# A change to a kernel

A Trainium2 kernel in raw Bass. Each change is traced through the code before it is run; then its result is given, and at the end why.

## The inputs

From the reference program:

~~~python
kernel_name = 'mk_cond_seq_d4_seqx_r4_5aba22'
~~~

The reference program's inputs, by name, type and shape:

~~~text
x: float32 [8, 256, 256]
cond_1024: float32 [8, 256]
L0_cond_W_ada: float32 [256, 1536]
L0_cond_b_ada: float32 [1536]
L0_cond_Wq: float32 [256, 256]
L0_cond_bq: float32 [256]
L0_cond_Wk: float32 [256, 256]
L0_cond_bk: float32 [256]
L0_cond_Wv: float32 [256, 256]
L0_cond_bv: float32 [256]
L0_cond_Wo: float32 [256, 256]
L0_cond_bo: float32 [256]
L0_cond_W1: float32 [256, 1024]
L0_cond_b1: float32 [1024]
L0_cond_W2: float32 [1024, 256]
L0_cond_b2: float32 [256]
L1_cond_Wqkv: float32 [256, 768]
L1_cond_Wproj: float32 [256, 256]
L1_cond_bproj: float32 [256]
L1_cond_W1: float32 [256, 1024]
L1_cond_b1: float32 [1024]
L1_cond_W2: float32 [1024, 256]
L1_cond_b2: float32 [256]
L1_cond_g1: float32 [256]
L1_cond_be1: float32 [256]
L1_cond_g2: float32 [256]
L1_cond_be2: float32 [256]
L1_cond_Wada: float32 [256, 1536]
L1_cond_bada: float32 [1536]
L2_cond_ln_g: float32 [256]
L2_cond_ln_b: float32 [256]
L2_cond_Wg: float32 [256, 256]
L2_cond_bg: float32 [256]
L2_cond_Wb: float32 [256, 256]
L2_cond_bb: float32 [256]
L2_cond_Wqkv: float32 [768, 256]
L2_cond_bqkv: float32 [768]
L2_cond_Wp: float32 [256, 256]
L2_cond_bp: float32 [256]
L2_cond_W1: float32 [1024, 256]
L2_cond_b1: float32 [1024]
L2_cond_W2: float32 [256, 1024]
L2_cond_b2: float32 [256]
L3_cond_Wqkv: float32 [256, 768]
L3_cond_bqkv: float32 [768]
L3_cond_Wproj: float32 [256, 256]
L3_cond_bproj: float32 [256]
L3_cond_W1: float32 [256, 1024]
L3_cond_b1: float32 [1024]
L3_cond_W2: float32 [1024, 256]
L3_cond_b2: float32 [256]
L3_cond_Wt: float32 [256, 1536]
L3_cond_bt: float32 [1536]
L3_cond_g1: float32 [256]
L3_cond_be1: float32 [256]
L3_cond_g2: float32 [256]
L3_cond_be2: float32 [256]
~~~

## The kernel

This version passes the check below. Parts that the changes do not touch are left out, as marked.

~~~python
from contextlib import ExitStack
import numpy as np
import concourse.bass as bass
from concourse import mybir
P = 128
B, N, D, H, FF = 8, 256, 256, 16, 1024
HD = D // H
T = N // P
KT = D // P
FT = FF // P
PAIRS = H // 2
LAYERS = 4
STEPS = LAYERS * B
HAS_MLP = (True, True, False, True)
CAUSAL = (False, True, False, False)
QKV_BIAS = (True, False, True, True)
SCORE_SCALE = (HD ** -0.5, HD ** -0.5, 1.0, HD ** -0.5)
MOD_STEP = (0, B, 2 * B + 1)
EPS = 1e-5
MASKED = -1e30
KB = 3 * 2 * HD
KM = KB + 2
# ... lines 23 to 25 left out
ALU = mybir.AluOpType
ACT = mybir.ActivationFunctionType
AX = mybir.AxisListType
VECS = {}
# ... lines 30 to 37 left out
NVEC = sum(c for _, c in VECS.values())
O_QKV, O_O = 0, KT * 3 * D
O_1 = O_O + KT * D
O_2 = O_1 + KT * FF
WCOLS = O_2 + FT * D
ADA = 6 * D
NROW = 5
NPAR = 4
class Step:
    def __init__(self, off, reg=None):
        self.off, self.reg = off, reg
        self.layer, self.par = off // B, off % 2
    def back(self, n):
        return Step(self.off - n, self.reg)
    def ahead(self, n):
        return Step(self.off + n, self.reg)
    @property
    def exists(self):
        return self.reg is not None or 0 <= self.off < STEPS
    @property
    def seq(self):
        b = self.off % B
        return b if self.reg is None else self.reg + b
    @property
    def wrapped_seq(self):
        return self.seq if self.reg is None else (self.reg + self.off % B) % B
    def _value(self, first, per, c):
        value = first * per + c
        if self.reg is None:
            return value
        assert value > 0
        return self.reg * per + value
    def count(self, per, c):
        return self._value(self.off, per, c)
    def mlp(self, per, c):
        return self._value(self.off - (B if self.layer > 2 else 0), per, c)
def cond_seq_blocks(nc, x, cond_t, vecs, rows, ada, weights, out):
    par_dram = nc.dram_tensor("par_dram", (LAYERS, B, NPAR, D), F32).ap()
    qk_dram = nc.dram_tensor("qk_dram", (2, 4, KT, P, N), F32).ap()
    with ExitStack() as ctx:
        def sb(name, shape, dt=F32):
            return ctx.enter_context(nc.sbuf_tensor(name, shape, dt))
        def sb_at(name, shape, offset):
            return nc.alloc_sbuf_tensor_at(name, shape, F32, offset=offset)
        def sem(name):
            return ctx.enter_context(nc.semaphore(name))
# ... lines 84 to 89 left out
        xn2 = sb("xn2", [P, T, D])
        ht2_lo = sb_at("ht2_lo", [P, KT, N], xn2_at)
        x_sb = sb("x_sb", [P, B, T, D])
# ... lines 93 to 102 left out
        par_sb = [sb(f"par_sb{i}", [P, NPAR, D]) for i in range(2)]
# ... lines 104 to 119 left out
        hid = sb("hid", [P, FT, N])
        xg = [sb(f"xg{i}", [P, T, D]) for i in range(2)]
        ht2_raw = xn2
        x1 = xg[0]
        prod = sb("prod", [P, T, D])
# ... lines 125 to 136 left out
        dense = [ctx.enter_context(nc.psum_tensor(f"dense{i}", [P, 512], F32)) for i in range(2)]
        s_bank = [ctx.enter_context(nc.psum_tensor(f"s_bank{i}", [P, 512], F32)) for i in range(2)]
        st_bank = [ctx.enter_context(nc.psum_tensor(f"st_bank{i}", [P, 512], F32)) for i in range(2)]
        o_bank = [ctx.enter_context(nc.psum_tensor(f"o_bank{i}", [P, 512], F32)) for i in range(2)]
# ... lines 141 to 154 left out
        ln2_stats, ln2_mv, ln2_veps, ln2_rstd, xn2_done = (
            sem(n) for n in ("ln2_stats", "ln2_mv", "ln2_veps", "ln2_rstd", "xn2_done"))
# ... lines 157 to 161 left out
            sem(n) for n in ("s_ps", "s_max", "max_hi", "max_lo", "max_ps", "max_sb", "max_ld"))
        st_ps, p_sb, o_ps, o_copy, ot_ps, rec_sb, ao_sb = (
            sem(n) for n in ("st_ps", "p_sb", "o_ps", "o_copy", "ot_ps", "rec_sb", "ao_sb"))
        aot_ps, aot_sb, proj_ps, prod1, xg1, x1_done = (
            sem(n) for n in ("aot_ps", "aot_sb", "proj_ps", "prod1", "xg1", "x1_done"))
        mod1_now, mod2_now = sem("mod1_now"), sem("mod2_now")
        ht2_ps, ht2_raw_sb, ht2_hi_sb, ht2_sb, w1_ps, gelu_sb, w2_ps, prod2, xg2, x2_done = (
            sem(n) for n in ("ht2_ps", "ht2_raw_sb", "ht2_hi_sb", "ht2_sb", "w1_ps", "gelu_sb", "w2_ps", "prod2", "xg2", "x2_done"))
        out_st = sem("out_st")
        def col(l, name, i):
            c = VECS[l, name][0] + i
            return vec[:, c:c + 1]
        def w_qkv(l, kt, c0, c1):
            return w_sb[l % 2][:, O_QKV + kt * 3 * D + c0:O_QKV + kt * 3 * D + c1]
        def w_o(l, kt):
            return w_sb[l % 2][:, O_O + kt * D:O_O + (kt + 1) * D]
        def w_1(l, parts, kt, j):
            return parts[l % 2][:, kt, j * P:(j + 1) * P].bitcast(F32R)
        def w_2(l, j):
            return w_sb[l % 2][:, O_2 + j * D:O_2 + (j + 1) * D]
        def wait(eng, s, value):
            if not isinstance(value, int) or value > 0:
                eng.wait_ge(s, value)
        def inputs_of(a):
            return a.exists and (a.reg is not None or a.off > 1)
        def modulation_of(g):
            return MOD_STEP.index(g.off) + 1 if g.reg is None and g.off in MOD_STEP else None
        def modulations_before(g):
            return 1 + sum(m < g.off for m in MOD_STEP)
        def run_steps(eng, step, after=None):
            def single(g):
                step(g)
                if after:
                    after(g)
            for l in range(LAYERS):
                first = 3
                for b in range(first):
                    single(Step(l * B + b))
                with eng.Fori(0, B - 1 - first, 2) as r:
                    r = nc.s_assert_within(r, 0, B - 3 - first, skip_runtime_bounds_check_because="the loop's last value")
                    step(Step(l * B + first, r))
                    step(Step(l * B + first + 1, r))
                single(Step(l * B + B - 1))
        def max_rows(eng, g, half):
            wait(eng, max_sb, g.count(2, half + 1))
            h0 = half * H // 2
            for part in range(2):
                dst = q_stack[g.par][KB + part:KB + part + 1, h0:h0 + H // 2, :]
                src = max_t[half][part * H // 2:(part + 1) * H // 2, :]
                eng.dma_start(dst, src).then_inc(max_ld, 16)
        def cols_bank(l, norm):
            return s_bank[norm] if l == 0 else dense[0]
        def split3(ap):
            return ap.rearrange("p (a n) -> p a n", a=2)
        block = ctx.enter_context(nc.Block())
        @block.sync
        def _(sp):
            def load_weights(l, c0, c1, loaded):
                sp.dma_start(w_sb[l % 2][:, c0:c1], weights[l][:, c0:c1]).then_inc(loaded[l], 16)
            sp.dma_start(cond_sb[:], cond_t).then_inc(cond_ld, 16)
            sp.dma_start(x_sb[:, 0], x[0].rearrange("(t p) d -> p t d", p=P)).then_inc(x_ld[0], 16)
            sp.dma_start(ada_sb[:, :, 0:2 * D], ada[0][:, :, 0:2 * D]).then_inc(ada_first_ld, 16)
            sp.dma_start(vec[:], vecs).then_inc(vec_ld, 16)
            sp.dma_start(ada_sb[:, :, 2 * D:ADA], ada[0][:, :, 2 * D:ADA]).then_inc(ada_ld, 16)
            sp.dma_start(x_sb[:, 1], x[1].rearrange("(t p) d -> p t d", p=P)).then_inc(x_ld[1], 16)
            load_weights(0, 0, O_O, wqkv_ld)
            sp.dma_start(row_in[:], rows[0].partition_broadcast(B)).then_inc(row_ld, 16)
# ... lines 229 to 232 left out
            def store_rows(l):
                sp.wait_ge(mod_done, l + 1)
                sp.dma_start(par_dram[l], row_out[:]).then_inc(par_st, 16)
            def next_modulation(l):
                if l < LAYERS:
                    sp.wait_ge(mod_done, l)
                    n = 1 if l == 2 else 3
                    sp.dma_start(ada_sb[:, :, 0:n * 2 * D], ada[l]).then_inc(ada_ld, 16)
                    sp.dma_start(row_in[:], rows[l].partition_broadcast(B)).then_inc(row_ld, 16)
            def spill(a):
                for part, tile, ready in ((0, q_hi, q_hi_sb), (1, q_lo, q_lo_sb), (2, k_hi, k_hi_sb), (3, k_lo, k_lo_sb)):
                    wait(sp, ready, a.count(1, 1))
                    dst = qk_dram[a.par, part].rearrange("t p n -> p t n")
                    sp.dma_start(dst, tile[:]).then_inc(q_spill if part < 2 else k_spill, 16)
            def rows_of(a, part):
                return qk_dram[a.par, part].rearrange("t (j r) n -> r (t j) n", j=4)
# ... lines 249 to 259 left out
            def step(g):
                a, c, done = g.ahead(1), g.back(1), g.back(2)
                mlp = c.exists and HAS_MLP[c.layer]
                if inputs_of(a):
                    spill(a)
                    stack(a)
                if g.reg is None:
                    wait(sp, x2_done, done.count(1, 1))
                sp.wait_ge(par_st, 16 * (g.layer + 1))
                src = par_dram[g.layer].rearrange("b r d -> b (r d)")[bass.ds(g.seq, 1) if g.reg is not None else slice(g.seq, g.seq + 1)]
                sp.dma_start(par_sb[g.par][:].rearrange("p r d -> p (r d)"),
                             src.rearrange("b n -> (b n)").partition_broadcast(P)).then_inc(par_ld, 16)
                if done.exists and done.layer == LAYERS - 1:
                    store(done)
                if mlp:
                    max_rows(sp, g, 1)
                if a.exists and HAS_MLP[g.layer]:
                    max_rows(sp, a, 0)
            def store(c):
                b = c.seq
                if c.reg is None:
                    sp.dma_start(out[b].rearrange("(t p) d -> p t d", p=P), x_sb[:, b]).then_inc(out_st, 16)
                else:
                    dst = out[bass.ds(b, 1)].rearrange("b (t p) d -> p (b t) d", p=P)
                    sp.dma_start(dst, x_sb[:, bass.ds(b, 1)].rearrange("p b t d -> p (b t) d")).then_inc(out_st, 16)
            def after(g):
                l, last_layer = g.layer, g.layer == LAYERS - 1
                if g.off == l * B:
                    wait(sp, x2_done, g.back(1).count(1, 1))
                    if HAS_MLP[l] and l > 0:
                        load_weights(l, O_2, WCOLS, w2_ld)
# ... lines 291 to 299 left out
            sp.wait_ge(kv_filled, 4)
            stack(Step(0))
            store_rows(0)
            spill(Step(1))
            sp.wait_ge(stack_ld, 144)
            stack(Step(1))
            sp.wait_ge(max_ld, 32)
            next_modulation(1)
            run_steps(sp, step, after)
            for i in (Step(STEPS - 2), Step(STEPS - 1)):
                sp.wait_ge(x2_done, i.count(1, 1))
                store(i)
            sp.wait_ge(out_st, 16 * B)
        @block.gpsimd
        def _(pool):
            nc.gpsimd.memset(ident[:], 0.0).then_inc(cleared, 1)
            nc.gpsimd.memset(ident_b[:], 0.0).then_inc(cleared, 1)
            nc.gpsimd.memset(mask_q[:], 0.0).then_inc(cleared, 1)
            nc.gpsimd.memset(mask_k[:], 0.0).then_inc(cleared, 1)
            nc.gpsimd.memset(eps_c[:], EPS).then_inc(consts, 1)
            nc.gpsimd.memset(half_c[:], -0.5).then_inc(consts, 1)
            pool.wait_ge(cleared, 4)
            for m in (ident, ident_b):
                nc.gpsimd.affine_select(out=m[:], in_=m[:], compare_op=ALU.not_equal, fill=1.0, base=0,
# ... lines 324 to 326 left out
            nc.gpsimd.affine_select(out=mask_k[:], in_=mask_k[:], compare_op=ALU.is_ge, fill=MASKED, base=0,
                                    pattern=[[0, 2], [1, P]], channel_multiplier=-1).then_inc(consts, 1)
            pool.wait_ge(consts, 2)
            def fill_stack(i):
                nc.gpsimd.memset(q_stack[i][:], 0.0).then_inc(q_filled, 1)
            def power(i, which, mv_s, veps_s, rstd_s):
                wait(pool, mv_s, i.count(1, 1))
                nc.gpsimd.tensor_tensor(veps[:, which, :], mv[:, which, :, 1], eps_c[:], ALU.add).then_inc(veps_s, 1)
                wait(pool, veps_s, i.count(1, 1))
                nc.gpsimd.tensor_tensor(rstd[:, which, :], veps[:, which, :], half_c[:], ALU.pow).then_inc(rstd_s, 1)
            def addend(c, which, s):
                if which:
                    src = x1[:]
                else:
                    src = (x_sb[:, bass.ds(c.seq, 1)] if c.reg is not None else x_sb[:, c.seq:c.seq + 1])[:, 0]
                row = 2 * which + 1
                nc.gpsimd.tensor_tensor(xg[which][:], src, par_sb[c.par][:, row:row + 1, :].to_broadcast([P, T, D]),
                                        ALU.add).then_inc(s, 1)
            def pick(i, norm, s):
                m = mod[:, i.layer, norm]
                src = m[:, :, :, bass.ds(i.seq, 1)] if i.reg is not None else m[:, :, :, i.seq:i.seq + 1]
                nc.gpsimd.tensor_copy(mod_now[:, norm], src).then_inc(s, 1)
            def split_w1(l):
# ... lines 350 to 353 left out
                for i in range(FT // 2):
# ... lines 355 to 357 left out
                    nc.gpsimd.tensor_copy(hi.bitcast(F32R), raw).then_inc(w1_hi_sb, 1)
                    pool.wait_ge(w1_hi_sb, before * FT // 2 + i + 1)
                    nc.gpsimd.tensor_tensor(lo.bitcast(F32R), raw, hi, ALU.subtract).then_inc(w1_split, 1)
            def step(g):
                c, a, n = g.back(1), g.ahead(1), g.ahead(2)
                if inputs_of(a):
                    pool.wait_ge(mod_cols, 2 * (a.layer + 1))
                    if g.reg is None:
                        wait(pool, ht1_sb, a.count(1, 0))
                    pick(a, 0, mod1_now)
                if c.exists:
                    power(c, 1, ln2_mv, ln2_veps, ln2_rstd)
                    if c.layer != 2:
                        pick(c, 1, mod2_now)
                    addend(c, 1, xg2)
                    if g.reg is None and g.off % B == 1 and g.layer > 0 and HAS_MLP[g.layer]:
                        split_w1(g.layer)
                wait(pool, par_ld, g.count(16, 16))
                if n.exists:
                    power(n, 0, ln1_mv, ln1_veps, ln1_rstd)
                else:
                    wait(pool, xg2, c.count(1, 1))
                    wait(pool, xn2_done, c.count(1, 1))
                addend(g, 0, xg1)
            power(Step(0), 0, ln1_mv, ln1_veps, ln1_rstd)
            pool.wait_ge(mod_cols, 1)
            pick(Step(0), 0, mod1_now)
            power(Step(1), 0, ln1_mv, ln1_veps, ln1_rstd)
            pool.wait_ge(ht1_sb, 1)
            pick(Step(1), 0, mod1_now)
            fill_stack(0)
            fill_stack(1)
            split_w1(0)
            run_steps(pool, step)
            last = Step(STEPS - 1)
            power(last, 1, ln2_mv, ln2_veps, ln2_rstd)
            pick(last, 1, mod2_now)
            addend(last, 1, xg2)
        @block.scalar
        def _(act):
            act.wait_ge(cond_ld, 16)
            nc.scalar.activation(silu_t[:], cond_sb[:], ACT.Exp, scale=-1.0).then_inc(silu_exp, 1)
            def hi_part(a, which, ps, bank, dst, done, spilled):
                wait(act, spilled, a.count(32, 0))
                wait(act, ps, a.count(1, 1))
                src = split3(dense[bank][:])
                if QKV_BIAS[a.layer]:
# ... lines 405 to 410 left out
            def query_hi(a):
                hi_part(a, "bq", q_ps, 0, q_hi, q_hi_sb, q_spill)
            def key_hi(a):
                hi_part(a, "bk", k_ps, 1, k_hi, k_hi_sb, k_spill)
            def value_copy(a):
                wait(act, v_ps, a.count(1, 1))
                wait(act, o_ps, a.count(4, 4 - 2 * 4))
                if a.off < 2:
                    act.wait_ge(kv_filled, 4)
                src = o_bank[1][:].rearrange("p (t h d) -> p t h d", t=T, h=H)
                nc.scalar.activation(v_aug[a.par][:, :, :, 0:HD], src, ACT.Copy).then_inc(v_sb, 1)
            def modulate(i, norm, bank, ready, v, dst, done):
                wait(act, ready, v)
                src = split3(bank[:])
                m = mod_now[:, norm]
                for t in range(KT):
                    ins = nc.scalar.activation(dst[:, t], src[:, t], ACT.Identity, scale=m[:, 0, t], bias=m[:, 1, t])
                ins.then_inc(done, 1)
            def modulate1(a):
                wait(act, v_ps, a.count(1, 0))
                wait(act, mod1_now, a.count(1, 1))
                modulate(a, 0, o_bank[1], ht1_ps, a.count(1, 1), ht1, ht1_sb)
            def modulate2(c):
                wait(act, mod2_now, c.mlp(1, 1))
                modulate(c, 1, dense[0], ht2_ps, c.mlp(1, 1), ht2_raw, ht2_raw_sb)
            def ao_transposed(c):
                l = c.layer
                wait(act, aot_ps, c.count(1, 1))
                wait(act, proj_ps, c.count(1, 0))
                src = split3(o_bank[0][:])
                for t in range(KT):
                    dst = ao_t[:, t]
                    if l == 1:
                        ins = nc.scalar.activation(dst, src[:, t], ACT.Identity)
                    elif l == 2:
                        ins = nc.scalar.activation(dst, src[:, t], ACT.Identity, scale=D ** -0.5, bias=bv_scaled[:, t:t + 1])
                    else:
                        ins = nc.scalar.activation(dst, src[:, t], ACT.Identity, bias=col(l, "bv", t))
                ins.then_inc(aot_sb, 1)
            def bring_table(func):
                nc.scalar.activation(table_out[:], eps_c[:, 0:1], func)
            def gelus(c):
                l = c.layer
                for i in range(FT // 2):
                    if i == 0:
                        wait(act, w2_ps, c.mlp(1, 0))
                    wait(act, w1_ps, c.mlp(4, i + 1))
                    src = split3(dense[(i + 1) % 2][:])
                    for k in range(2):
                        ins = nc.scalar.activation(hid[:, 2 * i + k], src[:, k], ACT.Gelu, bias=col(l, "b1", 2 * i + k))
                    ins.then_inc(gelu_sb, 1)
            def exps(g, *pairs):
                l = g.layer
                for p in pairs:
                    if p % 2 == 0:
                        wait(act, o_ps, g.count(4, p // 2 - 1) if p >= 4 else g.count(4, p // 2 + 3 - 4))
                    for kt in range(T):
                        wait(act, st_ps, g.count(16, 2 * p + kt + 1))
                        q0 = P if CAUSAL[l] and kt else 0
                        src = split3(st_bank[kt][:])[:, :, q0:N]
                        nc.scalar.activation(probs[p % 4][:, kt, :, q0:N], src, ACT.Exp,
                                             scale=SCORE_SCALE[l]).then_inc(p_sb, 1)
            def step(g):
                c, a = g.back(1), g.ahead(1)
                inputs, mlp = inputs_of(a), c.exists and HAS_MLP[c.layer]
                if inputs:
                    modulate1(a)
                if mlp:
                    exps(g, 0)
                    if inputs:
                        query_hi(a)
                    exps(g, 1)
                    if inputs:
                        key_hi(a)
                else:
                    max_rows(act, g, 0)
                    if inputs:
                        query_hi(a)
                        key_hi(a)
                    exps(g, 0, 1)
                exps(g, 2, 3)
                if mlp:
                    modulate2(c)
                if inputs:
                    value_copy(a)
                if mlp:
                    bring_table(ACT.Gelu)
                    gelus(c)
                    bring_table(ACT.Exp)
                else:
                    max_rows(act, g, 1)
                exps(g, 4, 5, 6, 7)
                ao_transposed(g)
            act.wait_ge(consts, 1)
            act.wait_ge(vec_ld, 16)
            nc.scalar.activation(bv_scaled[:], vec[:, VECS[2, "bv"][0]:VECS[2, "bv"][0] + KT], ACT.Copy,
                                 scale=D ** -0.5).then_inc(silu_exp, 1)
            act.wait_ge(silu_exp, 2)
            for first in (Step(0), Step(1)):
                modulate1(first)
                query_hi(first)
                key_hi(first)
                value_copy(first)
            run_steps(act, step)
            modulate2(Step(STEPS - 1))
            gelus(Step(STEPS - 1))
        @block.vector
        def _(dve):
            def fill_stack(i):
                nc.vector.memset(k_stack[i][:], 1.0).then_inc(kv_filled, 1)
                nc.vector.memset(v_aug[i][:], 1.0).then_inc(kv_filled, 1)
            fill_stack(0)
            dve.wait_ge(silu_exp, 1)
            nc.vector.tensor_scalar(silu_t[:], silu_t[:], 1.0, None, ALU.add).then_inc(silu_chain, 1)
            dve.wait_ge(silu_chain, 1)
            nc.vector.reciprocal(silu_t[:], silu_t[:]).then_inc(silu_chain, 1)
            dve.wait_ge(silu_chain, 2)
            nc.vector.tensor_tensor(silu_sb[:], cond_sb[:], silu_t[:], ALU.mult).then_inc(silu_done, 1)
            chained = [0]
            def link(ins):
                chained[0] += 1
                ins.then_inc(mod_chain, 1)
                dve.wait_ge(mod_chain, chained[0])
# ... lines 534 to 540 left out
                    def vec_of(name):
                        c = VECS[l, name][0]
                        return vec[:, c:c + KT].unsqueeze(2).to_broadcast([P, KT, B])
# ... lines 544 to 550 left out
                    def vec_of(name, per_norm, i):
                        c = VECS[l, name][0]
                        v = vec[:, c:c + 2 * per_norm * KT].rearrange("p (n s t) -> p n s t", n=2, s=per_norm)
                        return v[:, n0:n1, i].unsqueeze(3).to_broadcast([P, n1 - n0, KT, B])
                    shift, scale = (cols.rearrange("p (n s t) b -> p n s t b", n=2, s=2)[:, n0:n1, i] for i in range(2))
                    fac, add = (mod[:, l, n0:n1, i] for i in range(2))
                    def scale_plus_one():
                        for n in range(n1 - n0):
                            ins = stt(fac[:, n], scale[:, n], 1.0, vec_of("ada", 3, 1)[:, n], ALU.add, ALU.add)
                        return ins
# ... lines 561 to 593 left out
            def x_of(i):
                return x_sb[:, bass.ds(i.wrapped_seq, 1)][:, 0] if i.reg is not None else x_sb[:, i.seq]
            def norm_stats(src, which, s):
                for t in range(T):
                    ins = nc.vector.bn_stats(stats[:, which, t], src[:, t])
                ins.then_inc(s, 1)
            def norm_mv(which, s):
                for t in range(T):
                    ins = nc.vector.bn_aggr(mv[:, which, t], stats[:, which, t])
                ins.then_inc(s, 1)
            def normalize(i, src, which, rstd_s, dst, s):
                wait(dve, rstd_s, i.count(1, 1))
                for t in range(T):
                    ins = nc.vector.tensor_scalar(dst[:, t], src[:, t], mv[:, which, t, 0:1], rstd[:, which, t:t + 1],
                                                  ALU.subtract, ALU.mult)
                ins.then_inc(s, 1)
            def ln1_a(i):
                if i.layer == 0:
                    for q in range(3):
                        if q <= min(i.off, 2):
                            dve.wait_ge(x_ld[q], 32 if q == 2 else 16)
                norm_stats(x_of(i), 0, ln1_stats)
            def ln1_c(i):
                wait(dve, ht1_ps, i.count(1, 0))
                normalize(i, x_of(i), 0, ln1_rstd, xn1, xn1_done)
            def score_max(g, j):
                p, qt = j // 2, j % 2
                wait(dve, s_ps, g.count(16, j + 1))
                bank = s_bank[(j + (j >= 8)) % 2]
                k1 = P if CAUSAL[g.layer] and qt == 0 else N
                nc.vector.tensor_reduce(neg_max[:, qt, 2 * p:2 * p + 2], split3(bank[:])[:, :, 0:k1], AX.X, ALU.max,
                                        negate=True).then_inc(s_max, 1)
            def max_split(g, half):
                h0 = half * H // 2
                hi = max_parts[:, half, :, 0]
                lo = max_parts[:, half, :, 1]
                src = neg_max[:, :, h0:h0 + H // 2]
                wait(dve, max_ps, g.count(2, half + 1 - 2))
                wait(dve, s_max, g.count(16, 8 * half + 8))
                nc.vector.tensor_copy(hi.bitcast(F32R), src).then_inc(max_hi, 1)
                wait(dve, max_hi, g.count(2, half + 1))
                nc.vector.tensor_tensor(lo.bitcast(F32R), src, hi, ALU.subtract).then_inc(max_lo, 1)
            def max_copy(g, half):
                wait(dve, max_ps, g.count(2, half + 1))
                wait(dve, max_ld, g.count(64, 32 * half + 32 - 64))
                nc.vector.tensor_copy(max_t[half][:], s_bank[half % 2][0:H, 0:N]).then_inc(max_sb, 1)
# ... lines 640 to 651 left out
            def times_gate(c, src, row, s):
                for t in range(T):
                    ins = nc.vector.tensor_tensor(prod[:, t], src[:, t], par_sb[c.par][:, row], ALU.mult)
                ins.then_inc(s, 1)
            def residual(c, dst, src, which, ready, s):
                wait(dve, ready, c.count(1, 1))
                nc.vector.tensor_tensor(dst, src, xg[which][:], ALU.add).then_inc(s, 1)
            def first_residual(c):
                wait(dve, proj_ps, c.count(1, 1))
                wait(dve, par_ld, c.count(16, 16))
                wait(dve, x2_done, c.count(1, 0))
                if c.layer == 2:
                    residual(c, x1[:], split3(o_bank[0][:]), 0, xg1, x1_done)
                else:
                    times_gate(c, split3(o_bank[0][:]), 0, prod1)
                    wait(dve, prod1, c.mlp(1, 1))
                    residual(c, x1[:], prod[:], 0, xg1, x1_done)
            def second_residual(c):
                if c.layer == 2:
                    wait(dve, xn2_done, c.count(1, 1))
                    times_gate(c, xn2, 2, prod2)
                else:
                    wait(dve, w2_ps, c.mlp(1, 1))
                    times_gate(c, split3(dense[1][:]), 2, prod2)
                wait(dve, prod2, c.count(1, 1))
                residual(c, x_of(c), prod[:], 1, xg2, x2_done)
            def out_copy(g, q):
                wait(dve, o_ps, g.count(4, q + 1))
                wait(dve, ot_ps, g.count(4, q + 1 - 2))
                nc.vector.tensor_copy(o_sb[q % 2][:], o_bank[q % 2][:, 0:N]).then_inc(o_copy, 1)
            def out_norm(g, q):
                wait(dve, ot_ps, g.count(4, q + 1))
                o4 = o_bank[q % 2][:, N:2 * N].rearrange("p (t h d) -> p t h d", t=T, h=4)
                wait(dve, ao_sb, g.count(4, q))
                nc.vector.reciprocal(rec[:], o4[:, :, :, HD]).then_inc(rec_sb, 1)
                wait(dve, rec_sb, g.count(4, q + 1))
                if q == 0:
                    wait(dve, aot_ps, g.count(1, 0))
                dst = ao[:, :, 4 * HD * q:4 * HD * (q + 1)].rearrange("p t (h d) -> p t h d", h=4)
                nc.vector.tensor_tensor(dst, o4[:, :, :, 0:HD],
                                        rec[:].unsqueeze(3).to_broadcast([P, T, 4, HD]), ALU.mult).then_inc(ao_sb, 1)
            def second_norm(c):
                if c.layer != 2:
                    wait(dve, w1_ps, c.mlp(4, 0))
                normalize(c, x1, 1, ln2_rstd, xn2, xn2_done)
            def ht2_split(c):
                wait(dve, ht2_raw_sb, c.mlp(1, 1))
                nc.vector.tensor_copy(ht2[:].bitcast(F32R), ht2_raw[:]).then_inc(ht2_hi_sb, 1)
                wait(dve, ht2_hi_sb, c.mlp(1, 1))
                nc.vector.tensor_tensor(ht2_lo[:].bitcast(F32R), ht2_raw[:], ht2[:], ALU.subtract).then_inc(ht2_sb, 1)
            def query_lo(a):
                lo_part(a, "bq", 0, q_hi_sb, q_hi, q_lo, q_lo_sb, q_spill)
            def key_lo(a):
                lo_part(a, "bk", 1, k_hi_sb, k_hi, k_lo, k_lo_sb, k_spill)
            def maxima(g, *tiles):
                for j in tiles:
                    score_max(g, j)
            def step(g):
                c, a, n = g.back(1), g.ahead(1), g.ahead(2)
                inputs = inputs_of(a)
                modulated = modulation_of(g)
                maxima(g, 8, 9)
                if c.exists and HAS_MLP[c.layer]:
                    first_residual(c)
                    wait(dve, x1_done, c.count(1, 1))
                    norm_stats(x1, 1, ln2_stats)
                    wait(dve, ln2_stats, c.count(1, 1))
                    maxima(g, 10)
                    norm_mv(1, ln2_mv)
# ... lines 721 to 814 left out
            def first_norm(i):
                ln1_a(i)
                dve.wait_ge(ln1_stats, i.off + 1)
                norm_mv(0, ln1_mv)
                ln1_c(i)
# ... lines 820 to 824 left out
            query_lo(Step(0))
            key_lo(Step(0))
            modulation_rows(0)
            query_lo(Step(1))
            key_lo(Step(1))
            maxima(Step(0), *range(8))
            max_split(Step(0), 0)
            max_copy(Step(0), 0)
            run_steps(dve, step)
            last = Step(STEPS - 1)
            first_residual(last)
            wait(dve, x1_done, last.count(1, 1))
            norm_stats(x1, 1, ln2_stats)
            dve.wait_ge(ln2_stats, last.count(1, 1))
            norm_mv(1, ln2_mv)
            wait(dve, w1_ps, last.mlp(4, 0))
            normalize(last, x1, 1, ln2_rstd, xn2, xn2_done)
            ht2_split(last)
            second_residual(last)
        @block.tensor
        def _(pe):
            mm, tr = nc.tensor.matmul, nc.tensor.transpose
            def modulation_cols(l, norms=(0, 1)):
                if l == 0 and norms == (0,):
                    pe.wait_ge(ada_first_ld, 16)
                else:
                    pe.wait_ge(ada_ld, 16 * (l + 1))
                pe.wait_ge(cond_ld, 16)
# ... lines 853 to 862 left out
            def modulation_rows(l):
                pe.wait_ge(mod_cols, 2 * (l + 1))
                cs = silu_sb if l in (1, 3) else cond_sb
                for i, ch in enumerate((0, 1) if l == 2 else (2, 5)):
                    for kt in range(KT):
                        ins = mm(dense[0][0:B, i * D:(i + 1) * D], cs[:, kt], ada_cols(l, kt, ch * D, (ch + 1) * D),
                                 start=kt == 0, stop=kt == KT - 1)
                ins.then_inc(mod_ps, 1)
            def ada_cols(l, kt, c0, c1):
                return ada_sb[:, kt, c0:c1]
            def transposed(bank, src, ready):
                for t in range(T):
                    for kt in range(KT):
                        ins = tr(bank[:, kt * N + t * P:kt * N + (t + 1) * P], src[:, t, kt * P:(kt + 1) * P], ident[:])
                ins.then_inc(ready, 1)
            def ht1_t(a):
                wait(pe, xn1_done, a.count(1, 1))
                wait(pe, v_sb, a.count(1, 0))
                wait(pe, ao_sb, a.count(4, 4 - 2 * 4))
                transposed(o_bank[1], xn1, ht1_ps)
# ... lines 883 to 890 left out
            def qk_product(a, which, t, bank, ready):
                for kt in range(KT):
                    c0 = which * D + t * P
                    ins = mm(dense[bank][:, t * N:(t + 1) * N], w_qkv(a.layer, kt, c0, c0 + P), ht1[:, kt],
                             start=kt == 0, stop=kt == KT - 1)
                if t == KT - 1:
                    ins.then_inc(ready, 1)
            def k_product(a):
                wait(pe, k_lo_sb, a.count(1, 0))
                c = a.back(2)
                if c.off > 0 or c.reg is not None:
                    wait(pe, prod2, c.count(1, 0))
                for t in range(KT):
                    qk_product(a, 1, t, 1, k_ps)
            def v_product(a, t):
                for kt in range(KT):
                    ins = mm(o_bank[1][:, t * D:(t + 1) * D], ht1[:, kt, t * P:(t + 1) * P],
                             w_qkv(a.layer, kt, 2 * D, 3 * D), start=kt == 0, stop=kt == KT - 1)
                if t == T - 1:
                    ins.then_inc(v_ps, 1)
            def ao_turn(g):
                wait(pe, ao_sb, g.count(4, 4))
                transposed(o_bank[0], ao, aot_ps)
            def projection(c, t):
                if t == 0:
                    pe.wait_ge(w_ld[c.layer], 16)
                    wait(pe, aot_sb, c.count(1, 1))
                for kt in range(KT):
                    ins = mm(o_bank[0][:, t * D:(t + 1) * D], ao_t[:, kt, t * P:(t + 1) * P], w_o(c.layer, kt),
                             start=kt == 0, stop=kt == KT - 1)
                if t == T - 1:
                    ins.then_inc(proj_ps, 1)
            def ht2_t(c, a):
                wait(pe, xn2_done, c.count(1, 1))
                if a is not None and a.exists:
                    wait(pe, q_lo_sb, a.count(1, 1))
                transposed(dense[0], xn2, ht2_ps)
            def mlp_up(c, a, i, k):
                if k == 0:
                    if i == 0:
                        wait(pe, ht2_sb, c.mlp(1, 1))
                        if a is not None and a.exists:
                            wait(pe, k_lo_sb, a.count(1, 1))
                    elif i > 1:
                        wait(pe, gelu_sb, c.mlp(4, i - 1))
                    pe.wait_ge(w1_split, (c.layer - (c.layer > 2)) * FT // 2 + i + 1)
                j = 2 * i + k
                terms = [(w_1(c.layer, w, kt, j), h[:, kt]) for kt in range(KT)
                         for w, h in ((w1_hi, ht2), (w1_hi, ht2_lo), (w1_lo, ht2))]
                for n, (w, h) in enumerate(terms):
                    ins = mm(dense[(i + 1) % 2][:, k * N:(k + 1) * N], w, h.bitcast(F32R),
                             start=n == 0, stop=n == len(terms) - 1)
                if k == 1:
                    ins.then_inc(w1_ps, 1)
            def mlp_down(c, lo, hi):
                for i in range(lo, hi):
                    t, j = i // FT, i % FT
                    if i == 0:
                        pe.wait_ge(w2_ld[c.layer], 16)
                        wait(pe, gelu_sb, c.mlp(4, 3))
                    if i == 6:
                        wait(pe, gelu_sb, c.mlp(4, 4))
                    ins = mm(dense[1][:, t * D:(t + 1) * D], hid[:, j, t * P:(t + 1) * P], w_2(c.layer, j),
                             start=j == 0, stop=j == FT - 1)
                    if i == T * FT - 1:
                        ins.then_inc(w2_ps, 1)
            def score(g, *tiles):
                for j in tiles:
                    p, qt = j // 2, j % 2
                    pos = j + (j >= 8)
                    if j == 0:
                        wait(pe, stack_ld, g.count(144, 144))
                        wait(pe, s_max, g.count(16, 0))
                    elif j == 1:
                        wait(pe, max_sb, g.count(2, 0))
                    elif j == 9:
                        wait(pe, max_sb, g.count(2, 1))
                    elif j == 8:
                        wait(pe, s_max, g.count(16, 8))
                    else:
                        wait(pe, s_max, g.count(16, j - 1))
                    bank = s_bank[pos % 2]
                    causal = CAUSAL[g.layer]
                    k1 = P if causal and qt == 0 else N
                    for e in range(2):
                        ins = mm(bank[:, e * N:e * N + k1],
                                 q_stack[g.par][0:KB, 2 * p + e, qt * P:(qt + 1) * P].bitcast(F32R),
                                 k_stack[g.par][0:KB, p, 0:k1].bitcast(F32R), start=True, stop=not causal)
                        if causal:
                            ins = mm(bank[:, e * N + k1 - P:e * N + k1], ident_b[:], mask_q[:, 0], start=False, stop=True)
                    ins.then_inc(s_ps, 1)
            def max_turn(g, half):
                wait(pe, max_lo, g.count(2, half + 1))
                wait(pe, s_max, g.count(16, 7 if half == 0 else 16))
                for qt in range(T):
                    ins = tr(s_bank[half % 2][0:H, qt * P:(qt + 1) * P],
                             max_parts[:, half, qt].rearrange("p a h -> p (a h)"), ident[:])
                ins.then_inc(max_ps, 1)
            def score_t(g, *pairs):
                for p in pairs:
                    if p == 0:
                        wait(pe, max_ld, g.count(64, 32))
                    if p == PAIRS // 2:
                        wait(pe, max_ld, g.count(64, 64))
                    for kt in range(T):
                        wait(pe, p_sb, g.count(16, 2 * p + kt - 1))
                        causal = CAUSAL[g.layer]
                        q0 = P if causal and kt else 0
                        bank = split3(st_bank[kt][:])
                        ins = mm(bank[:, :, q0:N], k_stack[g.par][0:KM, p, kt * P:(kt + 1) * P].bitcast(F32R),
                                 q_stack[g.par][0:KM, 2 * p:2 * p + 2, q0:N].bitcast(F32R), start=True, stop=not causal)
                        if causal:
                            ins = mm(bank[:, :, kt * P:(kt + 1) * P], ident_b[:], mask_k[:], start=False, stop=True)
                        ins.then_inc(st_ps, 1)
            def values(g, q):
                if q == 0:
                    wait(pe, v_sb, g.count(1, 1))
                if q == 0 and g.off > 0:
                    wait(pe, x1_done, g.count(1, 0))
                elif q == 1:
                    if g.ahead(1).exists:
                        wait(pe, v_sb, g.count(1, 2))
                elif q > 1:
                    wait(pe, ao_sb, g.count(4, q - 1))
                wait(pe, p_sb, g.count(16, 4 * q + 4))
                for kt in range(T):
                    q0 = P if CAUSAL[g.layer] and kt else 0
                    for j in range(4):
                        pr = probs[(2 * q + j // 2) % 4]
                        ins = mm(o_bank[q % 2][32 * j:32 * j + 32, q0:N], v_aug[g.par][:, kt, 4 * q + j, :],
                                 pr[:, kt, j % 2, q0:N], start=kt == 0, stop=kt == T - 1)
                ins.then_inc(o_ps, 1)
            def out_turn(g, q):
                wait(pe, o_copy, g.count(4, q + 1))
                for t in range(T):
                    ins = tr(o_bank[q % 2][:, N + t * P:N + (t + 1) * P], o_sb[q % 2][:, t * P:(t + 1) * P], ident[:])
                ins.then_inc(ot_ps, 1)
            def step(g):
                c, a, n = g.back(1), g.ahead(1), g.ahead(2)
                inputs = inputs_of(a)
                modulated = modulation_of(g)
                score(g, 8, 9)
                if c.exists and HAS_MLP[c.layer]:
                    projection(c, 0)
                    projection(c, 1)
                    score(g, 10)
                    if inputs:
                        q_product(a, 0)
# ... lines 1039 to 1159 left out
            def products(a):
                q_product(a, 0)
                q_product(a, 1)
                k_product(a)
                for t in range(T):
                    v_product(a, t)
# ... lines 1166 to 1170 left out
            products(first)
            pe.wait_ge(q_lo_sb, 1)
            modulation_rows(0)
            ht1_t(Step(1))
            pe.wait_ge(mod_done, 1)
            products(Step(1))
            score(first, *range(8))
            max_turn(first, 0)
            run_steps(pe, step)
            last = Step(STEPS - 1)
            for t in range(T):
                projection(last, t)
            ht2_t(last, None)
            for i in range(FT // 2):
                for k in range(2):
                    mlp_up(last, None, i, k)
            mlp_down(last, 0, T * FT)
def _pack(inputs):
    g = {k: np.asarray(v) for k, v in inputs.items()}
    def tiles(w):
        return w.reshape(-1, P, w.shape[1]).transpose(1, 0, 2)
    def L(l, name):
        return g[f"L{l}_cond_{name}"]
    qkv2 = L(2, "Wqkv").reshape(D, 3, D).transpose(2, 1, 0).reshape(D, 3 * D)
    bqkv2 = L(2, "bqkv").reshape(D, 3).T
    weights = [
        (np.concatenate([L(0, "Wq"), L(0, "Wk"), L(0, "Wv")], 1), L(0, "Wo"), L(0, "W1"), L(0, "W2")),
        (L(1, "Wqkv"), L(1, "Wproj"), L(1, "W1"), L(1, "W2")),
        (qkv2, L(2, "Wp").T),
        (L(3, "Wqkv"), L(3, "Wproj"), L(3, "W1"), L(3, "W2")),
    ]
    ada = [L(0, "W_ada"), L(1, "Wada"), np.concatenate([L(2, "Wg").T, L(2, "Wb").T], 1), L(3, "Wt")]
    biases = (L(0, "b_ada"), L(1, "bada"), None, L(3, "bt"))
    vec = {
        (0, "ada"): biases[0], (0, "bq"): L(0, "bq"), (0, "bk"): L(0, "bk"), (0, "bv"): L(0, "bv"), (0, "b1"): L(0, "b1"),
        (1, "ada"): biases[1], (1, "b1"): L(1, "b1"),
        (2, "lg"): L(2, "ln_g"), (2, "lb"): L(2, "ln_b"), (2, "bg"): L(2, "bg"), (2, "bb"): L(2, "bb"),
        (2, "bq"): bqkv2[0], (2, "bk"): bqkv2[1], (2, "bv"): bqkv2[2],
        (3, "ada"): biases[3], (3, "bq"): L(3, "bqkv")[0:D], (3, "bk"): L(3, "bqkv")[D:2 * D],
        (3, "bv"): L(3, "bqkv")[2 * D:], (3, "b1"): L(3, "b1"),
    }
    for l in (1, 3):
        for n in ("g1", "be1", "g2", "be2"):
            vec[l, n] = L(l, n)
    vecs = np.concatenate([vec[k].reshape(-1, P) for k in VECS], 0).T
    rows = []
    for l in range(LAYERS):
        if l == 2:
            r = [L(2, "bg"), L(2, "ln_g"), L(2, "bb"), L(2, "ln_b"), L(2, "bp")]
        else:
            bo, b2 = L(l, "bo" if l == 0 else "bproj"), L(l, "b2")
            r = [biases[l][2 * D:3 * D], bo, biases[l][5 * D:], b2, b2]
        rows.append(np.stack(r))
    packed = {"x": g["x"], "cond_t": g["cond_1024"].T.reshape(KT, P, B).transpose(1, 0, 2), "vecs": vecs,
              "rows": np.stack(rows)}
    for l in range(LAYERS):
        packed[f"ada{l}"] = tiles(ada[l])
        packed[f"w{l}"] = np.concatenate([tiles(w).reshape(P, -1) for w in weights[l]], 1)
    return {k: np.ascontiguousarray(v) for k, v in packed.items()}
def kernel(**inputs):
# ... lines 1231 to 1234 left out
    t = {k: nc.dram_tensor(k, a.shape, mybir.dt.from_np(a.dtype), kind="ExternalInput").ap() for k, a in arrays.items()}
    out = nc.dram_tensor("out", (B, N, D), F32, kind="ExternalOutput").ap()
# ... lines 1237 to 1240 left out
~~~

## The check

Each version is built for the chip and then run in the instruction-level simulator with its race detector on. The run must end, and the outputs must be finite and agree with the reference within bounds. A version can fail by a data race, a semaphore race, a deadlock, NaN or inf, wrong values, a read of memory that it has not written, or a refusal by the build. The simulator fills memory that was never written with NaN and refuses most reads of bytes that still belong to an earlier tile.

## Change 1, to the kernel above

~~~diff
--- before.py
+++ after.py
@@ -168,6 +168,7 @@
         ht2_ps, ht2_raw_sb, ht2_hi_sb, ht2_sb, w1_ps, gelu_sb, w2_ps, prod2, xg2, x2_done = (
             sem(n) for n in ("ht2_ps", "ht2_raw_sb", "ht2_hi_sb", "ht2_sb", "w1_ps", "gelu_sb", "w2_ps", "prod2", "xg2", "x2_done"))
         out_st = sem("out_st")
+        w2_half_ps, prod2_half, x2_half = sem("w2_half_ps"), sem("prod2_half"), sem("x2_half")
         def col(l, name, i):
             c = VECS[l, name][0] + i
             return vec[:, c:c + 1]
@@ -184,6 +185,9 @@
                 eng.wait_ge(s, value)
         def inputs_of(a):
             return a.exists and (a.reg is not None or a.off > 1)
+        last_down = [dense[1][:, 0:D], dense[0][:, 0:D]]
+        def is_last(g):
+            return g.reg is None and g.off == STEPS - 1
         def modulation_of(g):
             return MOD_STEP.index(g.off) + 1 if g.reg is None and g.off in MOD_STEP else None
         def modulations_before(g):
@@ -306,10 +310,12 @@
             sp.wait_ge(max_ld, 32)
             next_modulation(1)
             run_steps(sp, step, after)
-            for i in (Step(STEPS - 2), Step(STEPS - 1)):
-                sp.wait_ge(x2_done, i.count(1, 1))
-                store(i)
-            sp.wait_ge(out_st, 16 * B)
+            sp.wait_ge(x2_done, STEPS - 1)
+            store(Step(STEPS - 2))
+            for t in range(T):
+                sp.wait_ge(x2_half, t + 1)
+                sp.dma_start(out[B - 1, t * P:(t + 1) * P, :], x_sb[:, B - 1, t]).then_inc(out_st, 16)
+            sp.wait_ge(out_st, 16 * (B + 1))
         @block.gpsimd
         def _(pool):
             nc.gpsimd.memset(ident[:], 0.0).then_inc(cleared, 1)
@@ -392,6 +398,7 @@
             last = Step(STEPS - 1)
             power(last, 1, ln2_mv, ln2_veps, ln2_rstd)
             pick(last, 1, mod2_now)
+            pool.wait_ge(x2_done, STEPS - 1)
             addend(last, 1, xg2)
         @block.scalar
         def _(act):
@@ -449,9 +456,9 @@
                 ins.then_inc(aot_sb, 1)
             def bring_table(func):
                 nc.scalar.activation(table_out[:], eps_c[:, 0:1], func)
-            def gelus(c):
+            def gelus(c, first=0, end=FT // 2):
                 l = c.layer
-                for i in range(FT // 2):
+                for i in range(first, end):
                     if i == 0:
                         wait(act, w2_ps, c.mlp(1, 0))
                     wait(act, w1_ps, c.mlp(4, i + 1))
@@ -470,7 +477,21 @@
                         src = split3(st_bank[kt][:])[:, :, q0:N]
                         nc.scalar.activation(probs[p % 4][:, kt, :, q0:N], src, ACT.Exp,
                                              scale=SCORE_SCALE[l]).then_inc(p_sb, 1)
+            def last_step(g):
+                c = g.back(1)
+                exps(g, 0, 1, 2, 3)
+                modulate2(c)
+                exps(g, 4, 5, 6, 7)
+                bring_table(ACT.Gelu)
+                gelus(c, 0, 2)
+                ao_transposed(g)
+                gelus(c, 2, 4)
+                modulate2(g)
+                gelus(g)
             def step(g):
+                if is_last(g):
+                    last_step(g)
+                    return
                 c, a = g.back(1), g.ahead(1)
                 inputs, mlp = inputs_of(a), c.exists and HAS_MLP[c.layer]
                 if inputs:
@@ -512,8 +533,6 @@
                 key_hi(first)
                 value_copy(first)
             run_steps(act, step)
-            modulate2(Step(STEPS - 1))
-            gelus(Step(STEPS - 1))
         @block.vector
         def _(dve):
             def fill_stack(i):
@@ -659,7 +678,10 @@
             def first_residual(c):
                 wait(dve, proj_ps, c.count(1, 1))
                 wait(dve, par_ld, c.count(16, 16))
-                wait(dve, x2_done, c.count(1, 0))
+                if is_last(c):
+                    wait(dve, xg2, c.count(1, 0))
+                else:
+                    wait(dve, x2_done, c.count(1, 0))
                 if c.layer == 2:
                     residual(c, x1[:], split3(o_bank[0][:]), 0, xg1, x1_done)
                 else:
@@ -706,7 +728,52 @@
             def maxima(g, *tiles):
                 for j in tiles:
                     score_max(g, j)
+            def last_residual(c):
+                wait(dve, xg2, c.count(1, 1))
+                for t in range(T):
+                    dve.wait_ge(w2_half_ps, t + 1)
+                    nc.vector.tensor_tensor(prod[:, t], last_down[t], par_sb[c.par][:, 2],
+                                            ALU.mult).then_inc(prod2_half, 1)
+                    dve.wait_ge(prod2_half, t + 1)
+                    nc.vector.tensor_tensor(x_sb[:, c.seq, t], prod[:, t], xg[1][:, t], ALU.add).then_inc(x2_half, 1)
+            def last_step(g):
+                c = g.back(1)
+                maxima(g, 8, 9)
+                first_residual(c)
+                wait(dve, x1_done, c.count(1, 1))
+                norm_stats(x1, 1, ln2_stats)
+                wait(dve, ln2_stats, c.count(1, 1))
+                maxima(g, 10)
+                norm_mv(1, ln2_mv)
+                maxima(g, 11)
+                second_norm(c)
+                maxima(g, 12, 13)
+                out_copy(g, 0)
+                maxima(g, 14)
+                out_norm(g, 0)
+                out_copy(g, 1)
+                maxima(g, 15)
+                max_split(g, 1)
+                max_copy(g, 1)
+                ht2_split(c)
+                out_norm(g, 1)
+                out_copy(g, 2)
+                out_norm(g, 2)
+                out_copy(g, 3)
+                out_norm(g, 3)
+                first_residual(g)
+                wait(dve, x1_done, g.count(1, 1))
+                norm_stats(x1, 1, ln2_stats)
+                dve.wait_ge(ln2_stats, g.count(1, 1))
+                norm_mv(1, ln2_mv)
+                second_norm(g)
+                ht2_split(g)
+                second_residual(c)
+                last_residual(g)
             def step(g):
+                if is_last(g):
+                    last_step(g)
+                    return
                 c, a, n = g.back(1), g.ahead(1), g.ahead(2)
                 inputs = inputs_of(a)
                 modulated = modulation_of(g)
@@ -831,16 +898,6 @@
             max_split(Step(0), 0)
             max_copy(Step(0), 0)
             run_steps(dve, step)
-            last = Step(STEPS - 1)
-            first_residual(last)
-            wait(dve, x1_done, last.count(1, 1))
-            norm_stats(x1, 1, ln2_stats)
-            dve.wait_ge(ln2_stats, last.count(1, 1))
-            norm_mv(1, ln2_mv)
-            wait(dve, w1_ps, last.mlp(4, 0))
-            normalize(last, x1, 1, ln2_rstd, xn2, xn2_done)
-            ht2_split(last)
-            second_residual(last)
         @block.tensor
         def _(pe):
             mm, tr = nc.tensor.matmul, nc.tensor.transpose
@@ -950,9 +1007,12 @@
                         wait(pe, gelu_sb, c.mlp(4, 3))
                     if i == 6:
                         wait(pe, gelu_sb, c.mlp(4, 4))
-                    ins = mm(dense[1][:, t * D:(t + 1) * D], hid[:, j, t * P:(t + 1) * P], w_2(c.layer, j),
+                    ps = last_down[t] if is_last(c) else dense[1][:, t * D:(t + 1) * D]
+                    ins = mm(ps, hid[:, j, t * P:(t + 1) * P], w_2(c.layer, j),
                              start=j == 0, stop=j == FT - 1)
-                    if i == T * FT - 1:
+                    if is_last(c) and j == FT - 1:
+                        ins.then_inc(w2_half_ps, 1)
+                    elif i == T * FT - 1:
                         ins.then_inc(w2_ps, 1)
             def score(g, *tiles):
                 for j in tiles:
@@ -1025,7 +1085,55 @@
                 for t in range(T):
                     ins = tr(o_bank[q % 2][:, N + t * P:N + (t + 1) * P], o_sb[q % 2][:, t * P:(t + 1) * P], ident[:])
                 ins.then_inc(ot_ps, 1)
+            def up(c, *tiles):
+                for i in tiles:
+                    for k in range(2):
+                        mlp_up(c, None, i, k)
+            def last_step(g):
+                c = g.back(1)
+                score(g, 8, 9)
+                projection(c, 0)
+                projection(c, 1)
+                score(g, 10)
+                score_t(g, 0)
+                score(g, 11)
+                score_t(g, 1)
+                score(g, 12)
+                score_t(g, 2)
+                score(g, 13)
+                ht2_t(c, None)
+                values(g, 0)
+                score_t(g, 3)
+                score(g, 14)
+                out_turn(g, 0)
+                score(g, 15)
+                values(g, 1)
+                max_turn(g, 1)
+                out_turn(g, 1)
+                up(c, 0, 1)
+                score_t(g, 4, 5, 6)
+                values(g, 2)
+                score_t(g, 7)
+                out_turn(g, 2)
+                values(g, 3)
+                up(c, 2)
+                out_turn(g, 3)
+                up(c, 3)
+                ao_turn(g)
+                mlp_down(c, 0, 2)
+                projection(g, 0)
+                projection(g, 1)
+                mlp_down(c, 2, 14)
+                wait(pe, gelu_sb, c.mlp(4, 4))
+                ht2_t(g, None)
+                mlp_down(c, 14, 16)
+                wait(pe, prod2, c.count(1, 1))
+                up(g, 0, 1, 2, 3)
+                mlp_down(g, 0, T * FT)
             def step(g):
+                if is_last(g):
+                    last_step(g)
+                    return
                 c, a, n = g.back(1), g.ahead(1), g.ahead(2)
                 inputs = inputs_of(a)
                 modulated = modulation_of(g)
@@ -1177,14 +1285,6 @@
             score(first, *range(8))
             max_turn(first, 0)
             run_steps(pe, step)
-            last = Step(STEPS - 1)
-            for t in range(T):
-                projection(last, t)
-            ht2_t(last, None)
-            for i in range(FT // 2):
-                for k in range(2):
-                    mlp_up(last, None, i, k)
-            mlp_down(last, 0, T * FT)
 def _pack(inputs):
     g = {k: np.asarray(v) for k, v in inputs.items()}
     def tiles(w):
~~~

### Trace

1. Hunks in order.
   - Semaphores `w2_half_ps`, `prod2_half`, `x2_half` are added.
   - `last_down` (halves of `dense[1]` and `dense[0]`) and `is_last` are added.
   - SP tail: the last store is split in two, and the `out_st` target becomes 16*(B+1).
   - Pool tail: a wait on `x2_done` precedes the last addend.
   - ACT: `gelus` takes a range, `last_step` is added and the tail is removed.
   - DVE: `first_residual` waits `xg2` at the last step, `last_residual` and `last_step` are added, the tail is removed.
   - PE: `mlp_down` has a new target and semaphore; `up` and `last_step` are added, the tail is removed.

   Here g=31 and c=30, both in layer 3. `mlp` subtracts 8, giving 23 and 22.

2. PE scores. Can the order 8,9,10..15 overwrite an unread bank? Tile 8 has pos 9, bank 1; tile 9 bank 0; tile 10 bank 1, waiting `s_max` 496+9, so tile 8 is reduced. Tiles 11 to 15 follow the same pattern, and DVE reduces each of tiles 11 to 14 before anything that waits on a later PE item. Score 14 needs 12 reduced; `maxima(g, 12, 13)` comes before `out_copy(g, 0)`. Score 15 needs 13. `max_turn(g, 1)` needs all 16; score 15 is already issued, and `values(g, 1)`, which DVE's `out_copy(g, 1)` needs first, is also ahead of it. No cycle.

3. The exp chain. `exps(g, 0, 1, 2, 3)` waits `o_ps` 123 and 124, from earlier steps. `score_t(g, 1)` waits `p_sb` 496+1 and +2; `score_t(g, 3)` waits +5 and +6. `values(g, 1)` waits 496+8, for which ACT has no other obstacle. `score_t(g, 4)` waits `max_ld` 2048: SP's step 31 runs `max_rows(sp, g, 1)` after `max_sb` 64, from DVE's `max_copy(g, 1)`, itself after `max_turn`. Half 0 came through SP's `max_rows(sp, a, 0)` at step 30, so removing ACT's `max_rows` branch loses nothing.

4. `up(c, 0, 1)` waits `ht2_sb` 23. That needs ACT's `modulate2(c)` (after exps 0 to 3) and `ht2_t(c, None)`, already issued. It also needs pool's `pick(c, 1, mod2_now)`, after `ln2_mv` 31. `exps(g, 4...)` then needs `o_ps` 125 and 126, both issued. `values(g, 2)` needs `p_sb` +12 and `ao_sb` 125. These all advance.

5. Does `ht2_t(c, None)` overwrite unread `dense[0]`, with no `q_lo_sb` wait? Query and key parts of 31 are spilled only after `q_lo_sb` and `k_lo_sb`, and scores of 31 wait `stack_ld` after that spill. The body of `stack` and the middle of `step` are left out, but `score(g, 8, 9)` waits `s_max` 504, hence tiles 0 to 7, whose j==0 carries `stack_ld` 144*32. Also `first_residual(c)` waits `x2_done` 30, so `dense[1]` of step 29 has been read before `xn2_done` 31. Both banks are free.

6. `up(c, 2)` waits `gelu_sb` 89 and `up(c, 3)` 90. ACT reaches `gelus(c, 0, 2)` after exps 4 to 7. Their last PE producer, `score_t(g, 7)`, is earlier than `up(c, 2)`. ACT then blocks in `ao_transposed(g)` on `aot_ps` 32; PE gets there without gelu 2 or 3. `ao_turn` needs `ao_sb` 128, from DVE's four `out_norm`s. Then `mlp_down(c, 0, 2)` waits `gelu_sb` 91, after `ao_transposed(g)` on ACT. No loop.

7. Interleaved accumulation. `mlp_down(c, 0, 2)` opens a group in `dense[1][:, 0:256]`; `projection(g, ...)` writes `o_bank[0]`; `ht2_t(g, None)` writes `dense[0]` while the group in `dense[1][:, 256:512]` has j 6 and 7 outstanding. The Trainium skill's PSUM page confines a first matmul's clearing to its own bank and quadrants, so neither partial sum is disturbed. The t=1 start occurs after t=0 has its j=7.

8. Is `dense[0]` read when `ht2_t(g, None)` writes? `wait(pe, gelu_sb, c.mlp(4, 4))` is 92; gelu i=3 reads `dense[0]`, so it is finished. `mlp_down` in `dense[1]` starts after 91, which covers gelu i=2.

9. `first_residual(g)` without `x2_done` 31: what did that wait protect? `prod`, `x1` and `xg`. `prod` was last read by the residual of c, and DVE waited `x1_done` 31. `x1` is `xg[0]`: pool's `addend(g, 0, xg1)` runs after `xg2` 31 and `xn2_done` 31, and DVE's in-place add waits `xg1` 32. `xg[1]` is not written there. Count of `prod1`: 31-8+1=24, matching layers 0, 1 and 3.

10. Next, `xg[1]`: it must survive until `second_residual(c)`, now late. Pool's `addend(last, 1, xg2)` waits `x2_done` 31, exactly that instruction's increment. Does this cycle? `second_residual(c)` follows `ht2_split(g)`, which needs `modulate2(g)`, hence `mod2_now` 24; `pick(last...)` precedes the new wait. `last_residual` waits `xg2` 32 after `x2_done` 31. Closed.

11. `mod_now[:, 1]` and `rstd`: `power(last)` waits `ln2_mv` 32. DVE gives it after `ht2_split(c)` has waited `ht2_raw_sb` 23, so `modulate2(c)` has read its factors. `rstd` of c was read by `xn2_done` 31, which pool waited for.

12. `xn2` holds `ht2_raw`, and `ht2_lo` is placed at `xn2_at`. `second_norm(g)` waits `w1_ps` 4*23=92, so every up matmul of c has finished; `ht2` is then free too. `hid`: `gelus(g)` waits `w2_ps` 23, after all of `mlp_down(c)`.

13. `dense[1]` between c and g: `second_residual(c)` reads it after `w2_ps` 23, and `wait(pe, prod2, c.count(1, 1))`, 31, precedes `up(g, 0, ...)`. `prod` at that point was last read by the first residual of g, `x1_done` 32 waited. Could PE wait for ever? DVE needs `ht2_t(g)` and items 14, 15, all issued before. Closed.

14. Final down: t=0 writes `dense[1]` after `gelu_sb` 95 (i=2, `dense[1]`); t=1 begins at i=8, after i==6 waited 96 (i=3, `dense[0]`). `w2_half_ps` becomes 1 at i=7, 2 at i=15. DVE reads `dense[1]` while PE writes `dense[0]`: different banks. Each multiply has one PSUM input and writes SBUF fp32. Row 2 and seq 7 match the old `times_gate` and `x_of`.

15. SP: stores 24 to 29 happen in steps 26 to 31, six; `store(Step(30))` after `x2_done` 31; two halves, each after its `x2_half`. 6+1+2=9, 16*9=144 = 16*(B+1). Nothing printed waits `x2_done` 32. Part of `after` is left out; it is unchanged.

16. Forecast. The riskiest accesses are the late read of `dense[1]` and `xg[1]` by `second_residual(c)`; `wait(pe, prod2, c.count(1, 1))` and `pool.wait_ge(x2_done, STEPS - 1)` close them. No fault was found, so the version should pass.

Verdict before the run: it passes the check (chance of passing: 88 in 100).

### Result

The version passed the check. It also gave the right result on a Trainium2 chip.

## Why change 1 passed

A near version failed with a data race:

~~~text
PsumBankConflict: PSUM bank conflict (core 0): DVE READ(dense1) and the earlier PE WRITE(dense1) both use PSUM bank 1, partitions 0-31, and nothing orders them: the earlier instruction is PE instruction #5804 and engine DVE is only synchronized with PE instructions through #5796.
Prior Instruction I-14331 :  PE Matmult out=[dt.float32@dense1_set+256:[[512, 128], [1, 256]]] in=[dt.float32@w_sb1_set+5888:[[6144, 128], [1, 256]], dt.float32@hid_set+1920:[[2048, 128], [1, 128]]] start_tensor_calc=False stop_tensor_calc=True tile_size=(128, 128) tile_position=(0, 0)  update:S[w2_half_ps]++1
[cut]
~~~

From that version to this one:

~~~diff
--- before.py
+++ after.py
@@ -186,4 +186,5 @@
         def inputs_of(a):
             return a.exists and (a.reg is not None or a.off > 1)
+        last_down = [dense[1][:, 0:D], dense[0][:, 0:D]]
         def is_last(g):
             return g.reg is None and g.off == STEPS - 1
@@ -732,5 +733,5 @@
                 for t in range(T):
                     dve.wait_ge(w2_half_ps, t + 1)
-                    nc.vector.tensor_tensor(prod[:, t], dense[1][:, t * D:(t + 1) * D], par_sb[c.par][:, 2],
+                    nc.vector.tensor_tensor(prod[:, t], last_down[t], par_sb[c.par][:, 2],
                                             ALU.mult).then_inc(prod2_half, 1)
                     dve.wait_ge(prod2_half, t + 1)
@@ -1007,5 +1008,6 @@
                     if i == 6:
                         wait(pe, gelu_sb, c.mlp(4, 4))
-                    ins = mm(dense[1][:, t * D:(t + 1) * D], hid[:, j, t * P:(t + 1) * P], w_2(c.layer, j),
+                    ps = last_down[t] if is_last(c) else dense[1][:, t * D:(t + 1) * D]
+                    ins = mm(ps, hid[:, j, t * P:(t + 1) * P], w_2(c.layer, j),
                              start=j == 0, stop=j == FT - 1)
                     if is_last(c) and j == FT - 1:
~~~

The easiest place to break is the tail's second MLP product, where the vector engine drains one half while PE computes the other. In the near version both halves lay in `dense[1]`. The message's instruction writes `dense1_set+256`, reads `hid_set+1920` (j=7, t=1) and increments `w2_half_ps`. The vector engine is synchronized only through #5796, eight matmuls before #5804. FT is 8, so #5796 is the last t=0 matmul. The wait `dve.wait_ge(w2_half_ps, t + 1)` at t=0 therefore orders the first half's read against the first group, but not against the t=1 matmuls in the same bank and partitions. Different columns do not help: the PSUM page of the Trainium skill says two engines on one bank and quadrant collide, and the message applies that rule.

`last_down = [dense[1][:, 0:D], dense[0][:, 0:D]]` sends t=1 to another bank, and both the matmul and the multiply use it. `dense[0]` is free by then: `wait(pe, gelu_sb, c.mlp(4, 4))` at i=6 (96 for the last step) precedes i=8, so gelu 3 has read it. Elsewhere the ordinary steps keep both halves in `dense[1]`, but there `w2_ps` rises only after all 16 matmuls. The late `second_residual(c)` is held by `wait(pe, prod2, c.count(1, 1))` and the pool's `x2_done` wait.

The trace in hindsight. The forecast was right. Step 14 decided it: with t=0 in `dense[1]` and t=1 in `dense[0]`, the read and the remaining matmuls use different banks, and waits 95 and 96 free those banks first. That is the place the near version's message marks. Steps 10 and 13 close the other moved reads, of `xg[1]` and `dense[1]`. Step 5 met the left-out `stack` and `step` and rested instead on the printed `stack_ld` and `s_max` waits; step 15 rested on the unseen part of `after` being unchanged. The result settles that the long new order does not deadlock in the simulator, and the chip gave the right result too.

To carry over. When a change lets one engine drain part of a matmul result while PE still computes the rest, check that the two parts lie in different PSUM banks (or quadrants), not merely in different columns, and that the new bank's last reader is waited for.
